# A change to a kernel

A Trainium2 kernel in raw Bass. Each change is traced through the code before it is run; then its result is given, and at the end why.

## The inputs

From the reference program:

~~~python
kernel_name = 'mk_perceiver_d1_seqx_r4_99ac55'
~~~

The reference program's inputs, by name, type and shape:

~~~text
x: float32 [1, 128, 256]
ctx_768: float32 [1, 12544, 192]
mask_BxS2_bk0: bool [1, 12544]
L0_xattn_ln_x_g: float32 [192]
L0_xattn_ln_x_b: float32 [192]
L0_xattn_ln_l_g: float32 [256]
L0_xattn_ln_l_b: float32 [256]
L0_xattn_qn_g: float32 [64]
L0_xattn_kn_g: float32 [64]
L0_xattn_Wq: float32 [256, 256]
L0_xattn_Wkv: float32 [512, 192]
L0_xattn_Wlkv: float32 [512, 256]
L0_xattn_Wo: float32 [256, 256]
L0_xattn_bo: float32 [256]
L0_attn_Wg: float32 [256, 8]
L0_attn_bg: float32 [8]
L0_attn_W1: float32 [8, 256, 512]
L0_attn_b1: float32 [8, 512]
L0_attn_W2: float32 [8, 512, 256]
L0_attn_b2: float32 [8, 256]
L0_ffn_Wg: float32 [256, 8]
L0_ffn_W1: float32 [8, 256, 512]
L0_ffn_b1: float32 [8, 512]
L0_ffn_W2: float32 [8, 512, 256]
L0_ffn_b2: float32 [8, 256]
~~~

## The kernel

This version passes the check below. Parts that the changes do not touch are left out, as marked.

~~~python
from contextlib import ExitStack
import concourse.bass as bass
from concourse import mybir
P = 128
ALU = mybir.AluOpType
ACT = mybir.ActivationFunctionType
F32 = mybir.dt.float32
F32R = mybir.dt.float32r
U8 = mybir.dt.uint8
AX_X = mybir.AxisListType.X
ABSMAX = bass.bass_isa.ReduceOp.absmax
LN_EPS = 1e-5
RMS_FLOOR = 1e-8
MASKED = 1e30
SAFE = 60.0
RING = 4
QUARTERS = 2
def wait_count(eng, sem, value):
    if isinstance(value, int) and value <= 0:
        return
    eng.wait_ge(sem, value)
def run_steps(eng, step, first, loop_first, loop_end, last):
    for s in range(first, loop_first):
        step(s, s)
    with eng.Fori(0, (loop_end - loop_first) // RING) as turn:
        for u in range(RING):
            step(turn * RING + (loop_first + u), loop_first + u)
    for s in range(loop_end, last + 1):
        step(s, s)
def perceiver_block(nc, t, out):
    NCTX, DC = t["ctx_768"].shape[1:]
    _, NL, DL = t["x"].shape
    DH = 64
    H = DL // DH
    E, _, HID = t["L0_attn_W1"].shape
    NT = NCTX // P
    NP = NT // 2
    CX = DC - P
    ONE = DC - 1
    CL = DL // P
    HC = HID // P
    SCALE = float(DH) ** -0.5
    assert NL == P and DL == 2 * P and NT == 2 * NP and H * NL == 512 and CX == P // 2
    FIRST, LAST = -2, NP - 1 + 3
    LOOP_FIRST = 4
    LOOP_END = LOOP_FIRST + (NP - 2 - LOOP_FIRST) // RING * RING
    with ExitStack() as ctx:
        def sb(name, shape, dt=F32):
            return ctx.enter_context(nc.sbuf_tensor(name, shape, dt))
        def sem(name):
            return ctx.enter_context(nc.semaphore(name))
        bank = [ctx.enter_context(nc.psum_tensor(f"bank{i}", [P, 512], F32)) for i in range(8)]
# ... lines 53 to 55 left out
        prep_used = [0]
        def prep(a, n):
            at = prep_used[0]
            prep_used[0] = at + a * n
            assert prep_used[0] <= E * HC * DL
            return prep_area[:, at:at + a * n].rearrange("p (a n) -> p a n", a=a)
        ident = sb("ident", [P, P])
# ... lines 63 to 66 left out
        at = iter(range(cols.shape[1]))
        def column(n=1):
            first = next(at)
            for _ in range(n - 1):
                next(at)
            return cols[:, first:first + n]
        ln_l_g, ln_l_b = column(CL), column(CL)
        ln_x_g, ln_x_b = column(2), column(2)
# ... lines 75 to 81 left out
        x_nat = sb("x_nat", [P, DL])
# ... lines 83 to 87 left out
        last_row = prep(1, P)[0:CX, 0]
        g_last = prep(1, P)[0:CX, 0]
        b_one = prep(2, P)
        one_col = sb("one_col", [P, 1])
        g_col = sb("g_col", [P, 2])
        b_neg = sb("b_neg", [P, 2])
        wk_hi = sb("wk_hi", [P, 2, DL], F32R)
        wk_lo = sb("wk_lo", [P, 2, DL], F32R)
        wv = sb("wv", [P, 2, H, DH + 1])
        lat = [sb(f"lat{n}", [P, DL]) for n in range(2)]
# ... lines 98 to 100 left out
        pow_out = sb("pow_out", [P, 2 * H])
        latT = sb("latT", [P, CL, P])
        qk = prep(2, DL)
# ... lines 104 to 107 left out
        shift = sb("shift", [P, 2])
        mask_f = sb("mask_f", [P, NT])
        bias = sb("bias", [P, NT])
        q_bd = prep(2, 2 * P)
        q_hi = sb("q_hi", [P, 2, 2 * P], F32R)
        q_lo = sb("q_lo", [P, 2, 2 * P], F32R)
        e_own = sb("e_own", [P, 512])
# ... lines 115 to 117 left out
        A_HI, B_HL, A_LO = slice(0, P), slice(P, P + 2 * CX), slice(DC + CX, 2 * DC)
# ... lines 119 to 126 left out
        k_sb = sb("k_sb", [P, 2, 2 * DL])
        k_sq = sb("k_sq", [P, 2 * DL])
        k_ss = sb("k_ss", [P, 2 * H])
        kn = sb("kn", [P, 2, 2, P])
        kT_hi = sb("kT_hi", [P, 2, 2, P], F32R)
        kT_lo = sb("kT_lo", [P, 2, 2, P], F32R)
        e_f32 = sb("e_f32", [P, 2, 512])
        e_hi = sb("e_hi", [P, 2, 512], F32R)
        e_lo = sb("e_lo", [P, 2, 512], F32R)
        uT = k_sb
        den_r = sb("den_r", [P, H])
        o_sb = sb("o_sb", [P, DL])
        oT = sb("oT", [P, CL, P])
        x_cur = [sb(f"x_cur{l}", [P, DL]) for l in range(3)]
        g_max = sb("g_max", [P, 4])
        g_e = sb("g_e", [P, E])
        g_p = sb("g_p", [P, 8, E])
        wgt = sb("wgt", [P, E])
        wgtT = sb("wgtT", [E, P])
        hT = e_f32[:].rearrange("p a (c n) -> p a c n", c=HC)
        U_BANK = [bank[0], bank[1]]
        XT_BANK, K_BANK, KT_BANK = bank[2], bank[3], bank[4]
        S_BANK = [bank[5], bank[6]]
# ... lines 150 to 156 left out
        last_gain_ready = sem("last_gain_ready")
        taken_off_in_psum = sem("taken_off_in_psum")
        dve_step = sem("dve_step")
        var_ready = sem("var_ready")
        rstd_ready = sem("rstd_ready")
        lat_ready = sem("lat_ready")
# ... lines 163 to 166 left out
        v_own_ready = sem("v_own_ready")
        qk_normed = sem("qk_normed")
# ... lines 169 to 171 left out
        bias_ready = sem("bias_ready")
        q_split = sem("q_split")
        own_kT_hi = sem("own_kT_hi")
        own_kT_split = sem("own_kT_split")
        own_scores = sem("own_scores")
        own_probs = sem("own_probs")
        prep_done = sem("prep_done")
# ... lines 179 to 190 left out
        xT_ready = sem("xT_ready")
# ... lines 192 to 198 left out
        kT_split = sem("kT_split")
        scores_ready = sem("scores_ready")
# ... lines 201 to 227 left out
        SMALL = 5
        block = ctx.enter_context(nc.Block())
        @block.sync
        def _(sp):
            sp.dma_start(x_nat[:], t["x"][0]).then_inc(x_nat_loaded, 16)
            sp.dma_start(wkvT[:], t["wkvT"].rearrange("c p n -> p c n")).then_inc(w_loaded["wkvT"], 16)
            sp.dma_start(wlkvT[:], t["wlkvT"].rearrange("(c p) n -> p c n", p=P)).then_inc(w_loaded["wlkvT"], 16)
            def load(i, r):
                wait_count(sp, xh_ready, i - RING + 1)
                sp.dma_start(x_in[:, r % RING], ctx_rows[bass.ds(i, 1)].rearrange("a p j d -> (a p) j d")
                             if not isinstance(i, int) else ctx_rows[i]).then_inc(x_loaded[r % RING], 16)
            for i in range(RING):
                load(i, i)
            for n, (l, src, dst) in enumerate(((0, t["L0_attn_W1"], w1[0]), (0, t["L0_attn_W2"], w2[0]),
# ... lines 242 to 244 left out
                if dst is w2[1]:
                    sp.wait_ge(own_probs, 1)
                with sp.Fori(0, 4 // QUARTERS) as turn:
                    for u in range(RING):
                        load((turn + (1 + n * (4 // QUARTERS))) * RING + u, u)
                        if u % (RING // QUARTERS) == 0:
                            part = bass.ds((turn * QUARTERS + u // (RING // QUARTERS)) * quarter, quarter)
                            sp.dma_start(dst[:, part], rows[:, part]).then_inc(experts_loaded[l], 16)
            done = RING * (1 + 16 // QUARTERS)
            run_steps(sp, load, done, done, done + (NP - done) // RING * RING, NP - 1)
# ... lines 255 to 258 left out
        def _(gp):
            gp.memset(ident[:], 0.0).then_inc(zeros_ready, 1)
            gp.memset(last_row, 0.0).then_inc(zeros_ready, 1)
            gp.memset(minus_half[:], -0.5).then_inc(consts_ready, 1)
            gp.memset(ones_row[:], 1.0).then_inc(consts_ready, 1)
            gp.wait_ge(zeros_ready, 2)
            gp.affine_select(out=ident[:], in_=ident[:], compare_op=ALU.not_equal, fill=1.0, base=0,
                             pattern=[[-1, P]], channel_multiplier=1).then_inc(consts_ready, 1)
            gp.affine_select(out=last_row, in_=last_row, compare_op=ALU.not_equal, fill=1.0, base=1 - CX,
                             pattern=[[0, P]], channel_multiplier=1).then_inc(consts_ready, 1)
            gp.iota(rank[:], [[-1, E]], base=E, channel_multiplier=0,
                    allow_small_or_imprecise_dtypes=True).then_inc(consts_ready, 1)
            def power(n, cols):
                gp.wait_ge(var_ready, n)
                gp.tensor_tensor(pow_out[:, 0:cols], pow_in[:, 0:cols], minus_half[:, 0:cols], ALU.pow).then_inc(rstd_ready, 1)
            gp.wait_ge(consts_ready, 5)
            power(1, 1)
            power(2, 1)
            gp.wait_ge(gain_ready, 1)
            gp.partition_all_reduce(amax[:], q_gain[:, 0:1], P, ABSMAX).then_inc(amax_ready, 1)
            def step(s, r):
                if 0 <= r + 1 < NP:
                    gp.wait_ge(x_var_ready, s + 1 + 1)
                    gp.tensor_tensor(x_rstd[:, (r + 1) % 2], x_var[:, (r + 1) % 2], minus_half[:, 0:2], ALU.pow).then_inc(x_rstd_ready, 1)
                if 0 <= r - 1 < NP:
                    i = s - 1
                    gp.wait_ge(k_ms_ready, i + 1)
                    wait_count(gp, kn_ready, i)
                    gp.tensor_tensor(k_rs[:], k_ms[:], minus_half[:, 0:2 * H], ALU.pow).then_inc(k_rs_ready, 1)
                    gp.wait_ge(k_in_sbuf, i + 1)
                    gp.wait_ge(k_rs_ready, i + 1)
                    wait_count(gp, kT_in_psum, i)
                    gp.tensor_tensor(kn[:].rearrange("p j c (g d) -> p (j c g) d", d=DH),
                                     k_sb[:, (r - 1) % 2].rearrange("p (g d) -> p g d", d=DH),
                                     k_rs[:].unsqueeze(2).broadcast_to([P, 2 * H, DH]),
                                     ALU.mult).then_inc(kn_ready, 1)
                if 0 <= r + 1 < NP:
                    i = s + 1
                    gp.wait_ge(x_hi_ready, i + 1)
                    both = x_hl[:, (r + 1) % RING]
                    gp.tensor_tensor(both[:, :, A_LO], xh[:, (r + 1) % 2, :, 0:P], both[:, :, A_HI].bitcast(F32), ALU.subtract)
                    gp.tensor_tensor(both[:, :, DC:DC + CX - 1], xh[:, (r + 1) % 2, :, P:ONE],
                                     both[:, :, P:ONE].bitcast(F32), ALU.subtract).then_inc(x_split, 1)
            step(-2, -2)
            step(-1, -1)
            power(3, 2 * H)
            run_steps(gp, step, 0, LOOP_FIRST, LOOP_END, LAST)
            power(4, 1)
            power(5, 1)
        @block.scalar
        def _(act):
            act.dma_start(cols[:], t["columns"]).then_inc(cols_loaded, 16)
            act.dma_start(wqT[:], t["wqT"].rearrange("(c p) n -> p c n", p=P)).then_inc(w_loaded["wqT"], 16)
            act.dma_start(mask_u8[:], t["mask_BxS2_bk0"][0].rearrange("(p a) -> p a", p=P)).then_inc(small_loaded, 16)
            act.dma_start(bo_row[:], t["L0_xattn_bo"].rearrange("(a n) -> a n", a=1)).then_inc(small_loaded, 16)
            act.dma_start(bg_row[:], t["L0_attn_bg"].rearrange("(a n) -> a n", a=1)).then_inc(small_loaded, 16)
            for l, n in enumerate(("attn", "ffn")):
                act.dma_start(b2[l][:], t[f"L0_{n}_b2"]).then_inc(small_loaded, 16)
            act.dma_start(woT[:], t["woT"].rearrange("(c p) n -> p c n", p=P)).then_inc(w_loaded["woT"], 16)
            def split_probs(i, j):
                act.wait_ge(probs_ready, 2 * i + j + 1)
                wait_count(act, probs_used, 2 * (i - 1) + j + 1)
                act.activation(e_hi[:, j], e_f32[:, j], ACT.Copy).then_inc(e_hi_ready, 1)
            def exponentials(i, j):
                act.wait_ge(scores_ready, 2 * i + j + 1)
                wait_count(act, e_split, 2 * (i - 1) + j + 1)
                tile = 2 * i + j
                b = bias[:, tile:tile + 1] if isinstance(i, int) else bias[:, bass.ds(tile, 1)]
                act.activation(e_f32[:, j], S_BANK[j][:], ACT.Exp, bias=b).then_inc(probs_ready, 1)
            def step(s, r):
                if 0 <= r - 1 < NP:
                    i = s - 1
                    act.wait_ge(k_in_psum, i + 1)
                    wait_count(act, k_summed, i)
                    act.activation(k_sq[:], K_BANK[:], ACT.Square).then_inc(k_squared, 1)
                if 0 <= r - 3 < NP:
                    split_probs(s - 3, 1)
                if 0 <= r - 2 < NP:
                    i = s - 2
                    act.wait_ge(kT_in_psum, i + 1)
                    wait_count(act, scores_ready, 2 * i)
                    act.activation(kT_hi[:].rearrange("p j c n -> p (j c n)"), KT_BANK[:], ACT.Copy).then_inc(kT_hi_ready, 1)
                if 0 <= r - 1 < NP:
                    i = s - 1
                    wait_count(act, kn_ready, i - 1)
                    act.activation(k_sb[:, (r - 1) % 2], K_BANK[:], ACT.Copy).then_inc(k_in_sbuf, 1)
                if 0 <= r < NP:
                    act.wait_ge(xT_in_psum, s + 1)
                    wait_count(act, k_in_psum, s)
                    act.activation(xT[:].rearrange("p j c n -> p (j c n)"), XT_BANK[:], ACT.Copy).then_inc(xT_ready, 1)
                if 0 <= r - 2 < NP:
                    exponentials(s - 2, 0)
                if 0 <= r + 1 < NP:
                    i = s + 1
                    act.wait_ge(xh_ready, i + 1)
                    wait_count(act, probs_used, 2 * (i - RING) + 2)
                    act.activation(x_hl[:, (r + 1) % RING, :, 0:ONE], xh[:, (r + 1) % 2], ACT.Copy).then_inc(x_hi_ready, 1)
                if 0 <= r - 2 < NP:
                    split_probs(s - 2, 0)
                    exponentials(s - 2, 1)
            step(-2, -2)
            step(-1, -1)
            act.wait_ge(qkv_in_psum, 1)
            act.activation(qk[:, 0], bank[1][:, 0:DL], ACT.Copy).then_inc(qk_ready, 1)
            act.wait_ge(qkv_in_psum, 2)
            act.activation(qk[:, 1], bank[7][:, 0:DL], ACT.Copy).then_inc(qk_ready, 1)
            act.activation(v_own[:, :, 0:DH], bank[7][:, DL:2 * DL].rearrange("p (h d) -> p h d", d=DH),
                           ACT.Copy).then_inc(v_own_ready, 1)
            step(0, 0)
            act.wait_ge(qkT_in_psum, 2)
            act.activation(kT_hi[:, 0], bank[6][:, 0:2 * P].rearrange("p (c n) -> p c n", c=2), ACT.Copy).then_inc(own_kT_hi, 1)
            step(1, 1)
            act.wait_ge(own_scores, 1)
            act.wait_ge(bias_ready, 1)
            act.activation(e_own[:], S_BANK[0][:], ACT.Exp, bias=shift[:, 1:2]).then_inc(own_probs, 1)
            run_steps(act, step, 2, LOOP_FIRST, LOOP_END, LAST)
            act.wait_ge(probs_used, 2 * NP)
            act.activation(uT[:, 0], U_BANK[0][:], ACT.Copy).then_inc(uT_ready, 1)
            act.wait_ge(oT_in_psum, 1)
            act.activation(oT[:].rearrange("p c n -> p (c n)"), bank[2][:, 0:DL], ACT.Copy).then_inc(oT_ready, 1)
            for l in range(2):
                act.wait_ge(xnT_in_psum, l + 1)
                act.activation(latT[:].rearrange("p c n -> p (c n)"), bank[2][:, 0:DL], ACT.Copy).then_inc(xnT_ready, 1)
                act.wait_ge(logits_max, l + 1)
                act.activation(g_e[:], bank[3][:, 0:E], ACT.Exp, bias=g_max[:, 0:1]).then_inc(gate_exp, 1)
                for e in range(E):
                    n = l * E + e
                    act.wait_ge(h_in_psum, n + 1)
                    wait_count(act, y_in_psum, n - 1)
                    for c in range(HC):
                        last = act.activation(hT[:, n % 2, c], bank[6 + n % 2][:, c * P:(c + 1) * P], ACT.Relu,
                                              bias=b1T[l][:, e * HC + c:e * HC + c + 1])
                    last.then_inc(h_ready, 1)
        @block.vector
        def _(dve):
            chain = [0]
            def link(ins):
                chain[0] += 1
                ins.then_inc(dve_step, 1)
                dve.wait_ge(dve_step, chain[0])
            def norm(n, dst, src):
                link(dve.bn_stats(stats[:], src))
                link(dve.bn_aggr(mean_var[:], stats[:]))
                dve.tensor_scalar(pow_in[:, 0:1], mean_var[:, 1:2], LN_EPS, None, ALU.add).then_inc(var_ready, 1)
                dve.wait_ge(rstd_ready, n)
                return dve.tensor_scalar(dst, src, mean_var[:, 0:1], pow_out[:, 0:1], ALU.subtract, ALU.mult)
            def slot_loads(i, r):
                if isinstance(i, int):
                    return 16 * (i // RING + 1)
                return (i - r % RING) * (16 // RING) + 16
            def split_probs(s, j):
                n = 2 * (s - 3) + j + 1
                dve.wait_ge(e_hi_ready, n)
                wait_count(dve, probs_used, n - 2)
                dve.tensor_tensor(e_lo[:, j], e_f32[:, j], e_hi[:, j].bitcast(F32), ALU.subtract).then_inc(e_split, 1)
            def step(s, r):
                if 0 <= r - 3 < NP:
                    split_probs(s, 0)
                if 0 <= r - 1 < NP:
                    i = s - 1
                    dve.wait_ge(k_squared, i + 1)
                    dve.tensor_reduce(k_ss[:], k_sq[:].rearrange("p (g d) -> p g d", d=DH), AX_X, ALU.add).then_inc(k_summed, 1)
                if 0 <= r - 3 < NP:
                    split_probs(s, 1)
                if 0 <= r - 1 < NP:
                    i = s - 1
                    dve.wait_ge(k_summed, i + 1)
                    wait_count(dve, k_rs_ready, i)
                    dve.tensor_scalar(k_ms[:], k_ss[:], 1.0 / DH, RMS_FLOOR ** 2, ALU.mult, ALU.max).then_inc(k_ms_ready, 1)
                if 0 <= r - 2 < NP:
                    dve.wait_ge(kT_hi_ready, s - 2 + 1)
                    dve.tensor_tensor(kT_lo[:].rearrange("p j c n -> p (j c n)"), KT_BANK[:],
                                      kT_hi[:].rearrange("p j c n -> p (j c n)").bitcast(F32), ALU.subtract).then_inc(kT_split, 1)
                if r + 2 < NP:
                    i, slot = s + 2, (r + 2) % RING
                    dve.wait_ge(x_loaded[slot], slot_loads(i, r + 2))
                    for j in range(2):
                        last = dve.bn_stats(x_stats[:, j], x_in[:, slot, j])
                    last.then_inc(x_stats_ready, 1)
                if 0 <= r + 1 < NP:
                    i, slot = s + 1, (r + 1) % RING
                    wait_count(dve, x_stats_ready, NP if r + 2 >= NP else i + 2)
                    dve.wait_ge(x_rstd_ready, i + 1)
                    wait_count(dve, x_split, i - 1)
                    wait_count(dve, xT_in_psum, i - 1)
                    for j in range(2):
                        last = dve.tensor_scalar(xh[:, (r + 1) % 2, j], x_in[:, slot, j, 0:ONE], x_mv[:, slot, j, 0:1],
                                                 x_rstd[:, (r + 1) % 2, j:j + 1], ALU.subtract, ALU.mult)
                    last.then_inc(xh_ready, 1)
                if r + 2 < NP and r + 1 < 0:
                    dve.wait_ge(x_stats_ready, s + 3)
                if 0 <= r < NP:
                    dve.wait_ge(xT_ready, s + 1)
                    dve.tensor_tensor(xT_lo[:], XT_BANK[:].rearrange("p (j c n) -> p j c n", j=2, c=2)[:, :, 0],
                                      xT[:, :, 0].bitcast(F32), ALU.subtract).then_inc(xT_split, 1)
                if r + 2 < NP:
                    i, slot = s + 2, (r + 2) % RING
                    for j in range(2):
                        last = dve.bn_aggr(x_mv[:, slot, j], x_stats[:, j])
                    last.then_inc(x_mv_ready, 1)
                    dve.wait_ge(x_mv_ready, i + 1)
                    dve.tensor_scalar(x_var[:, r % 2], x_mv[:, slot, :, 1], LN_EPS, None, ALU.add).then_inc(x_var_ready, 1)
            dve.memset(q_bd[:], 0.0)
            dve.memset(b_one[:], 0.0)
            dve.memset(v_own[:, :, DH:DH + 1], 1.0).then_inc(v_own_ready, 1)
            dve.memset(x_hl[:, :, :, DC + CX - 1:DC + CX].bitcast(F32), 0.0)
            dve.memset(wv[:, 0, :, DH:DH + 1], 0.0)
            link(dve.memset(x_hl[:, :, :, ONE:DC].bitcast(F32), 1.0))
            dve.wait_ge(x_nat_loaded, 16)
            link(norm(1, lat[0][:], x_nat[:]))
            norm(2, lat[1][:], lat[0][:]).then_inc(lat_ready, 1)
            dve.wait_ge(consts_ready, 5)
            link(dve.tensor_tensor(one_col[:], ident[:, CX - 1:CX], ident[:, P - 1:P], ALU.add))
            dve.wait_ge(cols_loaded, 16)
            link(dve.tensor_tensor(q_gain[:, 0:1], qn_g, kn_g, ALU.mult))
            dve.tensor_scalar(q_gain[:, 1:2], q_gain[:, 0:1], SCALE, None, ALU.mult).then_inc(gain_ready, 1)
            dve.tensor_scalar(g_last, last_row, ln_x_g[0:CX, 1:2], None, ALU.mult)
            dve.tensor_scalar(b_one[0:CX, 1], last_row, ln_x_g[0:CX, 1:2], None, ALU.mult)
            link(dve.tensor_scalar(b_neg[:], ln_x_b, -1.0, None, ALU.mult))
            dve.tensor_copy(b_one[:, 0, CX - 1::CX], b_neg[:, 0:1].broadcast_to([P, 2]))
            dve.tensor_copy(b_one[0:CX, 1, CX - 1::CX], b_neg[0:CX, 1:2].broadcast_to([CX, 2])).then_inc(last_gain_ready, 1)
            dve.tensor_copy(g_col[:, 0:1], ln_x_g[:, 0:1])
            dve.tensor_tensor(g_col[:, 1:2], one_col[:], ln_x_g[:, 1:2], ALU.mult)
            link(dve.tensor_copy(wv[:, 1, :, DH], one_col[:].broadcast_to([P, H])))
            link(dve.tensor_tensor(g_col[:, 1:2], ln_x_g[:, 1:2], g_col[:, 1:2], ALU.subtract))
            dve.wait_ge(latT_in_psum, 1)
            for c in range(CL):
                last = dve.tensor_scalar(latT[:, c], bank[0][:, c * P:(c + 1) * P], ln_l_g[:, c:c + 1],
                                         ln_l_b[:, c:c + 1], ALU.mult, ALU.add)
            last.then_inc(latT_ready, 1)
            step(-2, -2)
            dve.wait_ge(taken_off_in_psum, 1)
            for c in range(2):
                dve.scalar_tensor_tensor(out=wk[:, c], in0=wkvT[:, c, 0:DL], scalar=g_col[:, c:c + 1],
                                         in1=bank[5 + c][:, 0:DL], op0=ALU.mult, op1=ALU.subtract)
                last = dve.scalar_tensor_tensor(out=wv[:, c, :, 0:DH], in0=wkvT[:, c, DL:2 * DL].rearrange("p (h d) -> p h d", d=DH),
                                                scalar=g_col[:, c:c + 1],
                                                in1=bank[5 + c][:, DL:2 * DL].rearrange("p (h d) -> p h d", d=DH),
                                                op0=ALU.mult, op1=ALU.subtract)
            link(last)
            link(dve.tensor_copy(wk_hi[:], wk[:]))
            dve.tensor_tensor(wk_lo[:], wk[:], wk_hi[:].bitcast(F32), ALU.subtract).then_inc(prep_done, 1)
            step(-1, -1)
            dve.wait_ge(qk_ready, 2)
            link(dve.tensor_tensor(qk_sq[:], qk[:], qk[:], ALU.mult))
            link(dve.tensor_reduce(pow_in[:], qk_sq[:].rearrange("p a (h d) -> p (a h) d", d=DH), AX_X, ALU.add))
            dve.tensor_scalar(pow_in[:], pow_in[:], 1.0 / DH, RMS_FLOOR ** 2, ALU.mult, ALU.max).then_inc(var_ready, 1)
            step(0, 0)
            dve.wait_ge(rstd_ready, 3)
            dve.tensor_tensor(qk[:].rearrange("p a (h d) -> p (a h) d", d=DH), qk[:].rearrange("p a (h d) -> p (a h) d", d=DH),
                              pow_out[:].unsqueeze(2).broadcast_to([P, 2 * H, DH]), ALU.mult).then_inc(qk_normed, 1)
            dve.wait_ge(amax_ready, 1)
            link(dve.tensor_scalar(shift[:, 0:1], amax[:], -SCALE * DH, SAFE, ALU.mult, ALU.add))
            link(dve.tensor_scalar(shift[:, 1:2], shift[:, 0:1], 0.0, None, ALU.min))
            dve.wait_ge(small_loaded, 16 * SMALL)
            link(dve.tensor_scalar(mask_f[:], mask_u8[:], MASKED, -MASKED, ALU.mult, ALU.add))
            dve.tensor_scalar(bias[:], mask_f[:], shift[:, 1:2], None, ALU.add).then_inc(bias_ready, 1)
            dve.wait_ge(qkT_in_psum, 1)
            for half in range(2):
                rows = slice(half * DH, (half + 1) * DH)
                last = dve.tensor_scalar(q_bd[rows, :, half * P:(half + 1) * P],
                                         bank[5][rows, 0:2 * P].rearrange("p (c n) -> p c n", c=2),
                                         q_gain[rows, 1:2], None, ALU.mult)
            link(last)
            link(dve.tensor_copy(q_hi[:], q_bd[:]))
            dve.tensor_tensor(q_lo[:], q_bd[:], q_hi[:].bitcast(F32), ALU.subtract).then_inc(q_split, 1)
            dve.wait_ge(own_kT_hi, 1)
            dve.tensor_tensor(kT_lo[:, 0], bank[6][:, 0:2 * P].rearrange("p (c n) -> p c n", c=2),
                              kT_hi[:, 0].bitcast(F32), ALU.subtract).then_inc(own_kT_split, 1)
            run_steps(dve, step, 1, LOOP_FIRST, LOOP_END, LAST)
            dve.wait_ge(probs_used, 2 * NP)
            dve.tensor_copy(uT[:, 1], U_BANK[1][:]).then_inc(uT_ready, 1)
            dve.wait_ge(heads_in_psum, 1)
            heads = bank[7][:, 0:H * (DH + 1)].rearrange("p (h d) -> p h d", d=DH + 1)
            link(dve.reciprocal(den_r[:], heads[:, :, DH]))
            dve.tensor_tensor(o_sb[:].rearrange("p (h d) -> p h d", d=DH), heads[:, :, 0:DH],
                              den_r[:].unsqueeze(2).broadcast_to([P, H, DH]), ALU.mult).then_inc(o_ready, 1)
            dve.wait_ge(attn_in_psum, 1)
            link(dve.tensor_tensor(x_cur[0][:], bank[4][:, 0:DL], x_nat[:], ALU.add))
            for l in range(2):
                norm(3 + l + 1, lat[0][:], x_cur[l][:]).then_inc(xn_ready, 1)
                p, cand, first, rest, cand2, second, w_a, w_b = (g_p[:, k] for k in range(8))
                dve.wait_ge(logits_in_psum, l + 1)
# ... lines 542 to 544 left out
                link(dve.reciprocal(g_max[:, 2:3], g_max[:, 1:2]))
                link(dve.tensor_scalar(p, g_e[:], g_max[:, 2:3], None, ALU.mult))
                link(dve.tensor_reduce(g_max[:, 0:1], p, AX_X, ALU.max))
                link(dve.scalar_tensor_tensor(out=cand, in0=p, scalar=g_max[:, 0:1], in1=rank[:], op0=ALU.is_equal, op1=ALU.mult))
                link(dve.tensor_reduce(g_max[:, 1:2], cand, AX_X, ALU.max))
                link(dve.tensor_scalar(first, cand, g_max[:, 1:2], None, ALU.is_equal))
                if l == 0:
                    dve.tensor_tensor(wgt[:], first, p, ALU.mult).then_inc(wgt_ready, 1)
                else:
                    link(dve.scalar_tensor_tensor(out=rest, in0=first, scalar=-2.0, in1=p, op0=ALU.mult, op1=ALU.add))
# ... lines 555 to 561 left out
                    link(dve.reciprocal(g_max[:, 2:3], g_max[:, 3:4]))
                    dve.tensor_scalar(wgt[:], w_b, g_max[:, 2:3], None, ALU.mult).then_inc(wgt_ready, 1)
                dve.wait_ge(wgtT_in_psum, l + 1)
                dve.tensor_copy(wgtT[:], bank[4][0:E, 0:P]).then_inc(wgtT_ready, 1)
                dve.wait_ge(b2_in_psum, l + 1)
                link(dve.tensor_tensor(x_cur[l + 1][:], bank[5][:, 0:DL], x_cur[l][:], ALU.add))
                for e in range(E):
                    n = l * E + e
                    dve.wait_ge(y_in_psum, n + 1)
                    last = dve.scalar_tensor_tensor(out=x_cur[l + 1][:], in0=bank[n % 2][:, 0:DL], scalar=wgt[:, e:e + 1],
                                                    in1=x_cur[l + 1][:], op0=ALU.mult, op1=ALU.add)
                    last.then_inc(y_added, 1)
                    dve.wait_ge(y_added, n + 1)
            dve.tensor_copy(x_cur[0][0:1, 0:1], x_cur[2][0:1, 0:1]).then_inc(out_ready, 1)
        @block.tensor
        def _(pe):
            def turn(dst, src):
                return pe.transpose(dst, src, ident[0:src.shape[0], 0:src.shape[0]])
            pe.wait_ge(consts_ready, 5)
            pe.wait_ge(lat_ready, 1)
            for c in range(CL):
                last = turn(bank[0][:, c * P:(c + 1) * P], lat[1][:, c * P:(c + 1) * P])
            last.then_inc(latT_in_psum, 1)
            pe.wait_ge(w_loaded["wkvT"], 16)
            pe.wait_ge(last_gain_ready, 1)
            pe.matmul(bank[5][:], g_last, wkvT[0:CX, 1], start=True, stop=True)
            pe.matmul(bank[6][:], b_one[:, 0], wkvT[:, 0], start=True, stop=False)
            pe.matmul(bank[6][:], b_one[0:CX, 1], wkvT[0:CX, 1], start=False, stop=True).then_inc(taken_off_in_psum, 1)
            pe.wait_ge(latT_ready, 1)
            pe.wait_ge(w_loaded["wqT"], 16)
# ... lines 592 to 597 left out
            last.then_inc(qkv_in_psum, 1)
            def values(s, r, j):
                if not 0 <= r - 3 < NP:
                    return
                i = s - 3
                first, final = r == 3 and j == 0, r - 3 == NP - 1 and j == 1
                a_hi, a_lo, b_hl = (x_hl[:, (r - 3) % RING, j, part] for part in (A_HI, A_LO, B_HL))
                pe.wait_ge(e_hi_ready, 2 * i + j + 1)
                pe.matmul(U_BANK[0][:], a_hi, e_hi[:, j], start=first, stop=False)
                pe.matmul(U_BANK[0][:], a_lo, e_hi[:, j], start=False, stop=False)
                pe.matmul(U_BANK[1][:], b_hl, e_hi[:, j], start=first, stop=False)
                pe.wait_ge(e_split, 2 * i + j + 1)
                pe.matmul(U_BANK[1][:], b_hl, e_lo[:, j], start=False, stop=final)
                pe.matmul(U_BANK[0][:], a_hi, e_lo[:, j], start=False, stop=final).then_inc(probs_used, 1)
            def scores(j, split_sem, split):
                for c in range(2):
                    for k, (a, b) in enumerate(((kT_hi, q_hi), (kT_hi, q_lo), (kT_lo, q_hi))):
                        if (j, c, k) == (0, 0, 2):
                            pe.wait_ge(split_sem, split)
                        last = pe.matmul(S_BANK[j][:, c * 2 * P:(c + 1) * 2 * P], a[:, j, c], b[:, c],
                                         start=(k == 0), stop=(k == 2))
                return last
            def step(s, r):
                if 0 <= r - 1 < NP:
                    i = s - 1
                    pe.wait_ge(xT_ready, i + 1)
                    wait_count(pe, k_in_sbuf, i)
                    for j in range(2):
                        products = ((xT[:, j, 0], wk_hi[:, 0]), (xT[:, j, 0], wk_lo[:, 0]), (xT[:, j, 1], wk_hi[:, 1]),
                                    (xT[:, j, 1], wk_lo[:, 1]), (xT_lo[:, j], wk_hi[:, 0]))
                        for n, (a, b) in enumerate(products):
                            if (j, n) == (0, 4):
                                pe.wait_ge(xT_split, i + 1)
                            last = pe.matmul(K_BANK[:, j * DL:(j + 1) * DL], a, b, start=(n == 0), stop=(n == len(products) - 1))
                    last.then_inc(k_in_psum, 1)
                if 0 <= r - 2 < NP:
                    i = s - 2
                    pe.wait_ge(kn_ready, i + 1)
                    wait_count(pe, kT_split, i)
                    for j in range(2):
                        for c in range(2):
                            last = turn(KT_BANK[:, (2 * j + c) * P:(2 * j + c + 1) * P], kn[:, j, c])
                    last.then_inc(kT_in_psum, 1)
                values(s, r, 0)
                if 0 <= r < NP:
                    pe.wait_ge(x_split, s + 1)
                    wait_count(pe, xT_split, s)
                    for j in range(2):
                        turn(XT_BANK[:, 2 * j * P:(2 * j + 1) * P], xh[:, r % 2, j, 0:P])
                        last = turn(XT_BANK[:, (2 * j + 1) * P:(2 * j + 2) * P], x_hl[:, r % RING, j, B_HL].bitcast(F32))
                    last.then_inc(xT_in_psum, 1)
                values(s, r, 1)
                if 0 <= r - 2 < NP:
                    i = s - 2
                    pe.wait_ge(kT_hi_ready, i + 1)
                    for j in range(2):
                        wait_count(pe, probs_ready, 2 * i + j - 1)
                        scores(j, kT_split, i + 1).then_inc(scores_ready, 1)
            step(0, 0)
            pe.wait_ge(qk_normed, 1)
            pe.wait_ge(prep_done, 1)
            for a in range(2):
                for c in range(2):
                    last = turn(bank[5 + a][:, c * P:(c + 1) * P], qk[:, a, c * P:(c + 1) * P])
                last.then_inc(qkT_in_psum, 1)
            step(1, 1)
            pe.wait_ge(q_split, 1)
            pe.wait_ge(own_kT_hi, 1)
            scores(0, own_kT_split, 1).then_inc(own_scores, 1)
            pe.wait_ge(own_probs, 1)
            run_steps(pe, step, 2, LOOP_FIRST, LOOP_END, LAST)
            pe.wait_ge(v_own_ready, 2)
            pe.wait_ge(uT_ready, 2)
            for h in range(H):
                o = bank[7][:, h * (DH + 1):(h + 1) * (DH + 1)]
                pe.matmul(o, e_own[:, h * P:(h + 1) * P], v_own[:, h], start=True, stop=False)
                for c in range(2):
                    last = pe.matmul(o, uT[:, c, h * P:(h + 1) * P], wv[:, c, h], start=False, stop=(c == 1))
            last.then_inc(heads_in_psum, 1)
            pe.wait_ge(o_ready, 1)
            for c in range(CL):
                last = turn(bank[2][:, c * P:(c + 1) * P], o_sb[:, c * P:(c + 1) * P])
            last.then_inc(oT_in_psum, 1)
            pe.wait_ge(oT_ready, 1)
# ... lines 682 to 687 left out
            for l in range(2):
# ... lines 689 to 698 left out
                pe.wait_ge(experts_loaded[l], 16 * 8)
                def hidden(e):
                    n = l * E + e
                    wait_count(pe, h_ready, n - 1)
                    for c in range(HC):
                        for d in range(CL):
                            last = pe.matmul(bank[6 + n % 2][:, c * P:(c + 1) * P], w1[l][:, e * CL + d, c * P:(c + 1) * P],
                                             latT[:, d], start=(d == 0), stop=(d == CL - 1))
                    last.then_inc(h_in_psum, 1)
                hidden(0)
                pe.wait_ge(wgt_ready, l + 1)
                turn(bank[4][0:E, 0:P], wgt[:]).then_inc(wgtT_in_psum, 1)
                pe.wait_ge(wgtT_ready, l + 1)
                pe.matmul(bank[5][:, 0:DL], wgtT[:], b2[l][:], start=True, stop=True).then_inc(b2_in_psum, 1)
# ... lines 713 to 721 left out
_OUT = ("out", (1, 128, 256))
def kernel(**inputs):
# ... lines 724 to 730 left out
    layout["wqT"], layout["wlkvT"], layout["woT"] = w["Wq"].T, w["Wlkv"].T, w["Wo"].T
    def chunks(a):
        return np.stack([a[:P], np.concatenate([a[P:], a[P:]])])
    layout["wkvT"] = chunks(w["Wkv"].T)
    columns = [w["ln_l_g"].reshape(-1, P).T, w["ln_l_b"].reshape(-1, P).T, chunks(w["ln_x_g"]).T, chunks(w["ln_x_b"]).T,
               np.tile(w["qn_g"], 2)[:, None], np.tile(w["kn_g"], 2)[:, None]]
# ... lines 737 to 743 left out
    for name, value in layout.items():
        a = np.ascontiguousarray(value)
        arrays[f"in_{name}"] = a
        tensors[name] = nc.dram_tensor(f"in_{name}", a.shape, mybir.dt.from_np(a.dtype), kind="ExternalInput").ap()
    out = nc.dram_tensor(_OUT[0], _OUT[1], F32, kind="ExternalOutput").ap()
# ... lines 749 to 751 left out
~~~

## The check

Each version is built for the chip and then run in the instruction-level simulator with its race detector on. The run must end, and the outputs must be finite and agree with the reference within bounds. A version can fail by a data race, a semaphore race, a deadlock, NaN or inf, wrong values, a read of memory that it has not written, or a refusal by the build. The simulator fills memory that was never written with NaN and refuses most reads of bytes that still belong to an earlier tile.

## Change 1, to the kernel above

~~~diff
--- before.py
+++ after.py
@@ -14,6 +14,7 @@
 MASKED = 1e30
 SAFE = 60.0
 RING = 4
+WARM_UP = 24
 QUARTERS = 2
 def wait_count(eng, sem, value):
     if isinstance(value, int) and value <= 0:
@@ -133,6 +134,7 @@
         e_f32 = sb("e_f32", [P, 2, 512])
         e_hi = sb("e_hi", [P, 2, 512], F32R)
         e_lo = sb("e_lo", [P, 2, 512], F32R)
+        own_hi, own_lo = (a[:, 1, 0:2 * P].rearrange("p (c n) -> p c n", c=2) for a in (e_hi, e_lo))
         uT = k_sb
         den_r = sb("den_r", [P, H])
         o_sb = sb("o_sb", [P, DL])
@@ -280,6 +282,8 @@
                 if 0 <= r + 1 < NP:
                     gp.wait_ge(x_var_ready, s + 1 + 1)
                     gp.tensor_tensor(x_rstd[:, (r + 1) % 2], x_var[:, (r + 1) % 2], minus_half[:, 0:2], ALU.pow).then_inc(x_rstd_ready, 1)
+                if r == 0:
+                    power(3, 2 * H)
                 if 0 <= r - 1 < NP:
                     i = s - 1
                     gp.wait_ge(k_ms_ready, i + 1)
@@ -301,7 +305,6 @@
                                      both[:, :, P:ONE].bitcast(F32), ALU.subtract).then_inc(x_split, 1)
             step(-2, -2)
             step(-1, -1)
-            power(3, 2 * H)
             run_steps(gp, step, 0, LOOP_FIRST, LOOP_END, LAST)
             power(4, 1)
             power(5, 1)
@@ -365,13 +368,14 @@
             act.activation(v_own[:, :, 0:DH], bank[7][:, DL:2 * DL].rearrange("p (h d) -> p h d", d=DH),
                            ACT.Copy).then_inc(v_own_ready, 1)
             step(0, 0)
+            step(1, 1)
             act.wait_ge(qkT_in_psum, 2)
-            act.activation(kT_hi[:, 0], bank[6][:, 0:2 * P].rearrange("p (c n) -> p c n", c=2), ACT.Copy).then_inc(own_kT_hi, 1)
-            step(1, 1)
+            act.activation(own_hi, bank[6][:, 0:2 * P].rearrange("p (c n) -> p c n", c=2), ACT.Copy).then_inc(own_kT_hi, 1)
+            act.wait_ge(bias_ready, 1)
+            step(2, 2)
             act.wait_ge(own_scores, 1)
-            act.wait_ge(bias_ready, 1)
-            act.activation(e_own[:], S_BANK[0][:], ACT.Exp, bias=shift[:, 1:2]).then_inc(own_probs, 1)
-            run_steps(act, step, 2, LOOP_FIRST, LOOP_END, LAST)
+            act.activation(e_own[:], bank[7][:], ACT.Exp, bias=shift[:, 1:2]).then_inc(own_probs, 1)
+            run_steps(act, step, 3, LOOP_FIRST, LOOP_END, LAST)
             act.wait_ge(probs_used, 2 * NP)
             act.activation(uT[:, 0], U_BANK[0][:], ACT.Copy).then_inc(uT_ready, 1)
             act.wait_ge(oT_in_psum, 1)
@@ -397,9 +401,13 @@
                 ins.then_inc(dve_step, 1)
                 dve.wait_ge(dve_step, chain[0])
             def norm(n, dst, src):
+                variance(src)
+                return normalise(n, dst, src)
+            def variance(src):
                 link(dve.bn_stats(stats[:], src))
                 link(dve.bn_aggr(mean_var[:], stats[:]))
                 dve.tensor_scalar(pow_in[:, 0:1], mean_var[:, 1:2], LN_EPS, None, ALU.add).then_inc(var_ready, 1)
+            def normalise(n, dst, src):
                 dve.wait_ge(rstd_ready, n)
                 return dve.tensor_scalar(dst, src, mean_var[:, 0:1], pow_out[:, 0:1], ALU.subtract, ALU.mult)
             def slot_loads(i, r):
@@ -465,28 +473,31 @@
             dve.memset(wv[:, 0, :, DH:DH + 1], 0.0)
             link(dve.memset(x_hl[:, :, :, ONE:DC].bitcast(F32), 1.0))
             dve.wait_ge(x_nat_loaded, 16)
-            link(norm(1, lat[0][:], x_nat[:]))
-            norm(2, lat[1][:], lat[0][:]).then_inc(lat_ready, 1)
+            variance(x_nat[:])
             dve.wait_ge(consts_ready, 5)
             link(dve.tensor_tensor(one_col[:], ident[:, CX - 1:CX], ident[:, P - 1:P], ALU.add))
             dve.wait_ge(cols_loaded, 16)
+            link(dve.tensor_scalar(b_neg[:], ln_x_b, -1.0, None, ALU.mult))
+            link(normalise(1, lat[0][:], x_nat[:]))
+            variance(lat[0][:])
+            dve.tensor_scalar(g_last, last_row, ln_x_g[0:CX, 1:2], None, ALU.mult)
+            dve.tensor_scalar(b_one[0:CX, 1], last_row, ln_x_g[0:CX, 1:2], None, ALU.mult)
+            link(dve.tensor_copy(b_one[:, 0, CX - 1::CX], b_neg[:, 0:1].broadcast_to([P, 2])))
+            dve.tensor_copy(b_one[0:CX, 1, CX - 1::CX], b_neg[0:CX, 1:2].broadcast_to([CX, 2])).then_inc(last_gain_ready, 1)
+            normalise(2, lat[1][:], lat[0][:]).then_inc(lat_ready, 1)
             link(dve.tensor_tensor(q_gain[:, 0:1], qn_g, kn_g, ALU.mult))
             dve.tensor_scalar(q_gain[:, 1:2], q_gain[:, 0:1], SCALE, None, ALU.mult).then_inc(gain_ready, 1)
-            dve.tensor_scalar(g_last, last_row, ln_x_g[0:CX, 1:2], None, ALU.mult)
-            dve.tensor_scalar(b_one[0:CX, 1], last_row, ln_x_g[0:CX, 1:2], None, ALU.mult)
-            link(dve.tensor_scalar(b_neg[:], ln_x_b, -1.0, None, ALU.mult))
-            dve.tensor_copy(b_one[:, 0, CX - 1::CX], b_neg[:, 0:1].broadcast_to([P, 2]))
-            dve.tensor_copy(b_one[0:CX, 1, CX - 1::CX], b_neg[0:CX, 1:2].broadcast_to([CX, 2])).then_inc(last_gain_ready, 1)
-            dve.tensor_copy(g_col[:, 0:1], ln_x_g[:, 0:1])
-            dve.tensor_tensor(g_col[:, 1:2], one_col[:], ln_x_g[:, 1:2], ALU.mult)
-            link(dve.tensor_copy(wv[:, 1, :, DH], one_col[:].broadcast_to([P, H])))
-            link(dve.tensor_tensor(g_col[:, 1:2], ln_x_g[:, 1:2], g_col[:, 1:2], ALU.subtract))
+            step(-2, -2)
             dve.wait_ge(latT_in_psum, 1)
             for c in range(CL):
                 last = dve.tensor_scalar(latT[:, c], bank[0][:, c * P:(c + 1) * P], ln_l_g[:, c:c + 1],
                                          ln_l_b[:, c:c + 1], ALU.mult, ALU.add)
             last.then_inc(latT_ready, 1)
-            step(-2, -2)
+            dve.tensor_copy(g_col[:, 0:1], ln_x_g[:, 0:1])
+            dve.tensor_tensor(g_col[:, 1:2], one_col[:], ln_x_g[:, 1:2], ALU.mult)
+            link(dve.tensor_copy(wv[:, 1, :, DH], one_col[:].broadcast_to([P, H])))
+            link(dve.tensor_tensor(g_col[:, 1:2], ln_x_g[:, 1:2], g_col[:, 1:2], ALU.subtract))
+            step(-1, -1)
             dve.wait_ge(taken_off_in_psum, 1)
             for c in range(2):
                 dve.scalar_tensor_tensor(out=wk[:, c], in0=wkvT[:, c, 0:DL], scalar=g_col[:, c:c + 1],
@@ -498,21 +509,21 @@
             link(last)
             link(dve.tensor_copy(wk_hi[:], wk[:]))
             dve.tensor_tensor(wk_lo[:], wk[:], wk_hi[:].bitcast(F32), ALU.subtract).then_inc(prep_done, 1)
-            step(-1, -1)
             dve.wait_ge(qk_ready, 2)
             link(dve.tensor_tensor(qk_sq[:], qk[:], qk[:], ALU.mult))
             link(dve.tensor_reduce(pow_in[:], qk_sq[:].rearrange("p a (h d) -> p (a h) d", d=DH), AX_X, ALU.add))
             dve.tensor_scalar(pow_in[:], pow_in[:], 1.0 / DH, RMS_FLOOR ** 2, ALU.mult, ALU.max).then_inc(var_ready, 1)
             step(0, 0)
-            dve.wait_ge(rstd_ready, 3)
-            dve.tensor_tensor(qk[:].rearrange("p a (h d) -> p (a h) d", d=DH), qk[:].rearrange("p a (h d) -> p (a h) d", d=DH),
-                              pow_out[:].unsqueeze(2).broadcast_to([P, 2 * H, DH]), ALU.mult).then_inc(qk_normed, 1)
             dve.wait_ge(amax_ready, 1)
             link(dve.tensor_scalar(shift[:, 0:1], amax[:], -SCALE * DH, SAFE, ALU.mult, ALU.add))
             link(dve.tensor_scalar(shift[:, 1:2], shift[:, 0:1], 0.0, None, ALU.min))
             dve.wait_ge(small_loaded, 16 * SMALL)
             link(dve.tensor_scalar(mask_f[:], mask_u8[:], MASKED, -MASKED, ALU.mult, ALU.add))
             dve.tensor_scalar(bias[:], mask_f[:], shift[:, 1:2], None, ALU.add).then_inc(bias_ready, 1)
+            dve.wait_ge(rstd_ready, 3)
+            dve.tensor_tensor(qk[:].rearrange("p a (h d) -> p (a h) d", d=DH), qk[:].rearrange("p a (h d) -> p (a h) d", d=DH),
+                              pow_out[:].unsqueeze(2).broadcast_to([P, 2 * H, DH]), ALU.mult).then_inc(qk_normed, 1)
+            step(1, 1)
             dve.wait_ge(qkT_in_psum, 1)
             for half in range(2):
                 rows = slice(half * DH, (half + 1) * DH)
@@ -523,9 +534,9 @@
             link(dve.tensor_copy(q_hi[:], q_bd[:]))
             dve.tensor_tensor(q_lo[:], q_bd[:], q_hi[:].bitcast(F32), ALU.subtract).then_inc(q_split, 1)
             dve.wait_ge(own_kT_hi, 1)
-            dve.tensor_tensor(kT_lo[:, 0], bank[6][:, 0:2 * P].rearrange("p (c n) -> p c n", c=2),
-                              kT_hi[:, 0].bitcast(F32), ALU.subtract).then_inc(own_kT_split, 1)
-            run_steps(dve, step, 1, LOOP_FIRST, LOOP_END, LAST)
+            dve.tensor_tensor(own_lo, bank[6][:, 0:2 * P].rearrange("p (c n) -> p c n", c=2),
+                              own_hi.bitcast(F32), ALU.subtract).then_inc(own_kT_split, 1)
+            run_steps(dve, step, 2, LOOP_FIRST, LOOP_END, LAST)
             dve.wait_ge(probs_used, 2 * NP)
             dve.tensor_copy(uT[:, 1], U_BANK[1][:]).then_inc(uT_ready, 1)
             dve.wait_ge(heads_in_psum, 1)
@@ -578,6 +589,8 @@
             def turn(dst, src):
                 return pe.transpose(dst, src, ident[0:src.shape[0], 0:src.shape[0]])
             pe.wait_ge(consts_ready, 5)
+            for _ in range(WARM_UP):
+                turn(bank[3][:, 0:P], ident[:])
             pe.wait_ge(lat_ready, 1)
             for c in range(CL):
                 last = turn(bank[0][:, c * P:(c + 1) * P], lat[1][:, c * P:(c + 1) * P])
@@ -609,12 +622,12 @@
                 pe.wait_ge(e_split, 2 * i + j + 1)
                 pe.matmul(U_BANK[1][:], b_hl, e_lo[:, j], start=False, stop=final)
                 pe.matmul(U_BANK[0][:], a_hi, e_lo[:, j], start=False, stop=final).then_inc(probs_used, 1)
-            def scores(j, split_sem, split):
+            def scores(dst, hi, lo, split_sem, split):
                 for c in range(2):
-                    for k, (a, b) in enumerate(((kT_hi, q_hi), (kT_hi, q_lo), (kT_lo, q_hi))):
-                        if (j, c, k) == (0, 0, 2):
+                    for k, (a, b) in enumerate(((hi, q_hi), (hi, q_lo), (lo, q_hi))):
+                        if (c, k) == (0, 2) and split is not None:
                             pe.wait_ge(split_sem, split)
-                        last = pe.matmul(S_BANK[j][:, c * 2 * P:(c + 1) * 2 * P], a[:, j, c], b[:, c],
+                        last = pe.matmul(dst[:, c * 2 * P:(c + 1) * 2 * P], a[:, c], b[:, c],
                                          start=(k == 0), stop=(k == 2))
                 return last
             def step(s, r):
@@ -649,23 +662,25 @@
                 values(s, r, 1)
                 if 0 <= r - 2 < NP:
                     i = s - 2
+                    if r == 2:
+                        pe.wait_ge(q_split, 1)
+                        pe.wait_ge(own_kT_split, 1)
                     pe.wait_ge(kT_hi_ready, i + 1)
                     for j in range(2):
                         wait_count(pe, probs_ready, 2 * i + j - 1)
-                        scores(j, kT_split, i + 1).then_inc(scores_ready, 1)
+                        scores(S_BANK[j], kT_hi[:, j], kT_lo[:, j], kT_split, None if j else i + 1).then_inc(scores_ready, 1)
             step(0, 0)
+            step(1, 1)
             pe.wait_ge(qk_normed, 1)
             pe.wait_ge(prep_done, 1)
             for a in range(2):
                 for c in range(2):
                     last = turn(bank[5 + a][:, c * P:(c + 1) * P], qk[:, a, c * P:(c + 1) * P])
                 last.then_inc(qkT_in_psum, 1)
-            step(1, 1)
-            pe.wait_ge(q_split, 1)
-            pe.wait_ge(own_kT_hi, 1)
-            scores(0, own_kT_split, 1).then_inc(own_scores, 1)
-            pe.wait_ge(own_probs, 1)
-            run_steps(pe, step, 2, LOOP_FIRST, LOOP_END, LAST)
+            step(2, 2)
+            pe.wait_ge(v_own_ready, 2)
+            scores(bank[7], own_hi, own_lo, own_kT_split, 1).then_inc(own_scores, 1)
+            run_steps(pe, step, 3, LOOP_FIRST, LOOP_END, LAST)
             pe.wait_ge(v_own_ready, 2)
             pe.wait_ge(uT_ready, 2)
             for h in range(H):
~~~

### Trace

1. Hunks in order.
 - WARM_UP = 24 is a new constant. own_hi and own_lo are new views of e_hi[:,1,0:256] and e_lo[:,1,0:256].
 - GpSimd: power(3) moves into step when r == 0.
 - ScalarE: step(1,1) moves ahead of the own kT_hi copy, which now writes own_hi. bias_ready and step(2,2) come before the e_own exponential, which now reads bank[7].
 - VectorE: norm is split into variance and normalise. The b_one/b_neg/g_last/g_col work is reordered. step(-2) and step(-1) now run before the wk/wv folding, step(1,1) runs before q_bd, and own_lo replaces kT_lo[:,0].
 - TensorE: 24 transposes into bank[3], and scores takes its operands as arguments. step(1,1) moves ahead of the qk_normed and prep_done waits. step(2,2) gets q_split and own_kT_split waits. The own scores go to bank[7], and the own_probs wait is gone.

2. Warm-up. `turn(bank[3][:, 0:P], ident[:])` follows `pe.wait_ge(consts_ready, 5)`, so ident is complete. bank[3] is K_BANK, next written by TensorE itself with start=True at n == 0. PSUM writes land in issue order on that engine, and ScalarE reads bank[3] only after k_in_psum. Closed.

3. variance/normalise. Does the second variance overwrite mean_var or pow_in too early? `link(normalise(1, ...))` completes first, and normalise waits rstd_ready 1, so power(1) has read pow_in. power(2) writes pow_out only at var_ready 2, after that link. pow_in is next written by the tensor_reduce, after normalise(2) waited rstd_ready 2. Closed.

4. VectorE setup order. b_one[:,0] is zeroed early, before several links, and b_neg is linked before its readers. last_row and ident are covered by consts_ready 5. one_col is linked before g_col reads it. g_col[:,1] is written unlinked, but the next link waits on a later instruction of the same queue before the subtract. Nothing fails here.

5. power(3) at GpSimd step 0. It comes after x_rstd for i=1, which needs x_var_ready 2 from VectorE step(-1). It needs var_ready 3, issued before VectorE step(0,0). VectorE's wait for rstd_ready 3 comes after step(0,0), whose x_rstd_ready 2 was produced before power(3). No cycle.

6. TensorE step(1,1), the moved call. The removed order was wait qk_normed, wait prep_done, qk transposes, step(1,1). The waits that used to precede the call are therefore qk_normed >= 1 and prep_done >= 1. At r=1 the first branch has i=0:
 `pe.wait_ge(xT_ready, i + 1)` is xT_ready >= 1, and `wait_count(pe, k_in_sbuf, i)` with 0 emits nothing. Only at (0,4) comes `pe.wait_ge(xT_split, 1)`.
 Who writes wk_hi and wk_lo? VectorE, with `link(dve.tensor_copy(wk_hi[:], wk[:]))` and then the wk_lo subtract with `.then_inc(prep_done, 1)`. The question is whether xT_ready >= 1 implies that prep_done has fired.

7. Chain behind xT_ready 1. ScalarE step(0,0) raises it after xT_in_psum >= 1; `wait_count(act, k_in_psum, 0)` is empty. Earlier ScalarE waits are qkv_in_psum 2 and those of steps -2 and -1.
 xT_in_psum 1 comes from TensorE step(0,0), after `pe.wait_ge(x_split, 1)`; xT_split 0 is empty.
 x_split 1 comes from GpSimd step(-1), which waits x_var_ready 1 and x_hi_ready 1; its queue before that has powers 1 and 2 and gain_ready.
 x_hi_ready 1 comes from ScalarE step(-1), which waits xh_ready 1.
 xh_ready 1 comes from VectorE step(-1,-1). That call now stands before `dve.wait_ge(taken_off_in_psum, 1)` and all the wk writes. x_var_ready 1 is from step(-2) and gain_ready is earlier still.
 No member of the chain lies after the wk writes in the VectorE queue.

8. Could another wait cover it? xT_split 1 is raised in VectorE step(0,0), after the wk writes, so the matmuls from (0,4) onward are covered. The first four of j=0 are not. xh_ready 2 also comes from step(0,0), but ScalarE waits for it after issuing the xT copy. The TensorE lines between the wqT wait and qkv_in_psum are partly left out. In the printed VectorE code the only named signal that follows the wk writes before step(0,0), apart from var_ready 3, is prep_done, and its TensorE wait is printed after step(1,1). So four matmuls read wk_hi/wk_lo unordered against the writes.

9. Timing of that pair. After xh_ready 1, VectorE finishes step(-1), then does four scalar_tensor_tensor ops of 256 elements, a 512-element copy and a 512-element subtract. In parallel come one ScalarE copy, two GpSimd subtractions, four transposes and one ScalarE copy. The two paths have similar length, so either order is possible. If the read comes first it finds unwritten bytes. In both cases the accesses lack an ordering edge, which a race detector reports if the write comes first.

10. Own scores. bank[7] held k and v, which ScalarE reads for qk[:, 1] and v_own, and `pe.wait_ge(v_own_ready, 2)` precedes the write. v_own_ready has two producers, but both must have fired for 2. ScalarE reads bank[7] after own_scores. heads_in_psum writes bank[7] much later, after uT_ready 2, which is behind the ScalarE queue. Closed.

11. own_hi/own_lo in e_hi[:,1] and e_lo[:,1]. The first real writer is split_probs(0,1) in ScalarE step 3, after `act.wait_ge(own_scores, 1)`. VectorE writes e_lo[:,1] after e_hi_ready 2, which follows it. Step 2 writes only e_hi[:,0]. Closed.

12. Banks 5 and 6 at TensorE step 2. q_split and own_kT_split both follow VectorE's reads of bank[5] and bank[6]. ScalarE's read of bank[6] precedes own_kT_hi, which VectorE waits for. Closed. In `scores`, the j=1 call passes None, but kT_split was already awaited at j=0.

13. Deadlock check. VectorE step(1,1) needs k_squared 1, hence TensorE step(1,1), which needs xT_split 1 from VectorE step(0,0): available. ScalarE step(2,2) needs scores_ready 1, kT_in_psum 1 and bias_ready, none of which needs e_own. VectorE's q_split needs qkT_in_psum 1, raised before TensorE step(2,2). No cycle.

14. Weighing. The only fault found is the moved step(1,1) on TensorE, which lost prep_done ahead of its first K matmuls, while VectorE's step(-1) moved ahead of the fold and so removed any accidental ordering. The missing edge holds on every schedule. An unwritten read (G) is the alternative face if the matmul comes early. The forecast is a data race on wk_hi/wk_lo.

Verdict before the run: it fails with a data race (chance of passing: 4 in 100).

### Result

The version failed with a data race.

~~~text
RaceCondition: Single-core race (core 0)
READ(wk_hi) without proper synchronization with prior op WRITE(wk_hi) which is DVE instruction #45, but this READ is only synchronized with DVE instructions through #37.
Prior Instruction I-1241 : DVE TensorCopy wait:S[dve_step]>=13 out=[dt.float32r@wk_hi_set:[[512, 128], [1, 512]]] in=[dt.float32@w2_1_set+2560:[[8192, 128], [1, 512]]]  update:S[dve_step]++1
Current Instruction I-1862 :  PE Matmult wait:S[xT_ready]>=1 out=[dt.float32@bank3_set:[[512, 128], [1, 256]]] in=[dt.float32r@wk_hi_set:[[512, 128], [1, 256]], dt.float32r@xT_set:[[512, 128], [1, 128]]] start_tensor_calc=True stop_tensor_calc=False tile_size=(128, 128) tile_position=(0, 0) 
~~~

## Trying a fix

Step 6 found this fault: DVE #45 is the `wk_hi` copy, and PE I-1862, waiting `xT_ready` >= 1, covers DVE only through #37. The repair puts `prep_done` ahead of TensorE `step(1, 1)`; that one wait also covers `wk_lo`.

~~~diff
--- before.py
+++ after.py
@@ -671,7 +671,7 @@
                         scores(S_BANK[j], kT_hi[:, j], kT_lo[:, j], kT_split, None if j else i + 1).then_inc(scores_ready, 1)
             step(0, 0)
+            pe.wait_ge(prep_done, 1)
             step(1, 1)
             pe.wait_ge(qk_normed, 1)
-            pe.wait_ge(prep_done, 1)
             for a in range(2):
                 for c in range(2):
~~~

`prep_done` is raised by the `wk_lo` subtract, behind the linked `wk_hi` copy, so all K matmuls follow both writes. VectorE reaches it after `taken_off_in_psum`, which TensorE raises before `step(0, 0)`, so no cycle arises. `qk_normed` still guards the qk transposes. The remaining risk is a second race in the reordered setup that this report hid, perhaps through a left-out line; none is visible in the printed chains. Chance of passing: 88 in 100.

The patched version passed the check.

The pass confirms that `prep_done` ahead of TensorE `step(1, 1)` cures the race and that the reordering hid no further fault that the check sees; the patched version was not run on a chip. The change is kept whole, except that the call waits for the wk fold again. The first K matmul, which reads no `wk_lo`, waits longer than its operands need. Inside `step` at r=1, before the K matmuls, the wait would serve too.

## Why change 1 failed

A read on one engine needs a semaphore path from the write on another engine; the message reports that this path is missing. Before the change, `pe.wait_ge(prep_done, 1)` stood ahead of the call and gave that path for both tensors. The change took that wait from ahead of the call and also put VectorE `step(-1, -1)` ahead of the wk fold, so `xT_ready` does not give the path either. The Trainium skill's architecture overview says the engines run in parallel and synchronize only through semaphores, so a chip could read `wk_hi` too early (not run).

The trace in hindsight. The forecast was right. Steps 6 to 8 decided it: `prep_done` lost before the call, and a chain that ends at VectorE `step(-1, -1)`. The message does not name `wk_lo`; by the code the second K matmul reads it over the same uncovered path.

Step 8 is false in "the only named signal that follows the wk writes before step(0,0), apart from var_ready 3, is prep_done": the links there also raise `dve_step`, and I-1241 itself updates it. No printed TensorE line waits on it, so the conclusion stands. Step 8 also touched left-out TensorE lines, and the message settles that they add no edge. Step 9's timing is an estimate, not run. The pass of the patched version settles, for the simulator, the doubts closed in steps 10 to 13.

To carry over. When a call is moved above semaphore waits in one engine's stream, check each operand it reads or writes against those waits. Trace the remaining waits back to the queue that made the conflicting access, to see whether one of them is raised after that access, especially if the same change reorders that queue too.
